# A third PSUM bank for the score maxima, and a rearranged start-up: separate row-clearing semaphores, one clear and one set-up wait moved

A Trainium2 kernel in raw Bass, reviewed for correctness before it was run.

## The reference

~~~python
import numpy as np
import jax
import jax.numpy as jnp
def _softmax(x, axis=-1):
    return jax.nn.softmax(x, axis=axis)
def _gelu(x):
    return jax.nn.gelu(x, approximate=True)
def _silu(x):
    return jax.nn.silu(x)
def _sigmoid(x):
    return jax.nn.sigmoid(x)
def _layernorm(x, axis=-1, eps=1e-05):
    m = jnp.mean(x, axis=axis, keepdims=True)
    v = jnp.var(x, axis=axis, keepdims=True)
    return (x - m) / jnp.sqrt(v + eps)
def _scatter_add(tgt, idx, src, axis=0):
    return tgt.at[idx].add(src)
def _segment_sum(src, seg, n):
    return jax.ops.segment_sum(src, seg, n)
kernel_name = 'mk_seq_preln_d1_jaxref_r8_27d99e'
def setup_inputs(seed: int=0):
    np.random.seed(seed)
    _w = jnp.asarray
    def _L0_attn_setup():
        import jax, jax.numpy as jnp
        import numpy as np
        HIDDEN = 128
        HEADS = 16
        HEAD = HIDDEN // HEADS
        def _ternary_weight(key, shape):
            g = jax.random.normal(key, shape, dtype=jnp.float32)
            return jnp.where(jnp.abs(g) < 0.6, 0.0, jnp.sign(g)).astype(jnp.float32)
        def _tlin(x, w, s, b):
            return jnp.einsum('bsh,oh->bso', x, w) * s + b
        key = jax.random.key(seed)
        ks = jax.random.split(key, 10)
        x = jax.random.normal(ks[0], (2, 256, HIDDEN), dtype=jnp.float32)
        d = {'x': x}
        names = ['q', 'k', 'v', 'o']
        for i, n in enumerate(names):
            d[f'w_{n}'] = _ternary_weight(ks[1 + i], (HIDDEN, HIDDEN))
            d[f's_{n}'] = jnp.float32(0.02)
            d[f'b_{n}'] = jax.random.normal(ks[5 + i], (HIDDEN,), dtype=jnp.float32) * 0.02
        return d
    _L0_attn_in = _L0_attn_setup()
    def _L0_ffn_setup():
        import jax, jax.numpy as jnp
        import numpy as np
        NUM_TRUE = 8
        NUM_NULL = 2
        NUM_EXPERTS = NUM_TRUE + NUM_NULL
        TOP_K = 2
        key = jax.random.key(seed)
        k0, k1, k2 = jax.random.split(key, 3)
        B, S, D = (4, 256, 128)
        inputs = jax.random.normal(k0, (B, S, D), dtype=jnp.float32)
        gate_w = jax.random.normal(k1, (NUM_EXPERTS, D), dtype=jnp.float32) * 0.02
        gate_b = jnp.zeros((NUM_EXPERTS,), dtype=jnp.float32)
        expert_w = jax.random.normal(k2, (NUM_TRUE, D, D), dtype=jnp.float32) * 0.02
        expert_b = jnp.zeros((NUM_TRUE, D), dtype=jnp.float32)
        return {'inputs': inputs, 'gate_w': gate_w, 'gate_b': gate_b, 'expert_w': expert_w, 'expert_b': expert_b}
    _L0_ffn_in = _L0_ffn_setup()
    _d = {'L0_attn_x': _L0_attn_in['x'], 'L0_attn_w_q': _L0_attn_in['w_q'], 'L0_attn_s_q': _L0_attn_in['s_q'], 'L0_attn_b_q': _L0_attn_in['b_q'], 'L0_attn_w_k': _L0_attn_in['w_k'], 'L0_attn_s_k': _L0_attn_in['s_k'], 'L0_attn_b_k': _L0_attn_in['b_k'], 'L0_attn_w_v': _L0_attn_in['w_v'], 'L0_attn_s_v': _L0_attn_in['s_v'], 'L0_attn_b_v': _L0_attn_in['b_v'], 'L0_attn_w_o': _L0_attn_in['w_o'], 'L0_attn_s_o': _L0_attn_in['s_o'], 'L0_attn_b_o': _L0_attn_in['b_o'], 'L0_ffn_gate_w': _L0_ffn_in['gate_w'], 'L0_ffn_gate_b': _L0_ffn_in['gate_b'], 'L0_ffn_expert_w': _L0_ffn_in['expert_w'], 'L0_ffn_expert_b': _L0_ffn_in['expert_b']}
    _x0 = _d['L0_attn_x']
    _d['L0_attn_x'] = jax.random.normal(jax.random.fold_in(jax.random.key(seed), 1), (8, 512, 128), dtype=_x0.dtype)
    del _x0
    return _d
def reference(L0_attn_x, L0_attn_w_q, L0_attn_s_q, L0_attn_b_q, L0_attn_w_k, L0_attn_s_k, L0_attn_b_k, L0_attn_w_v, L0_attn_s_v, L0_attn_b_v, L0_attn_w_o, L0_attn_s_o, L0_attn_b_o, L0_ffn_gate_w, L0_ffn_gate_b, L0_ffn_expert_w, L0_ffn_expert_b):
    def _L0_attn_ref(x, w_q, s_q, b_q, w_k, s_k, b_k, w_v, s_v, b_v, w_o, s_o, b_o):
        import jax, jax.numpy as jnp
        import numpy as np
        HIDDEN = 128
        HEADS = 16
        HEAD = HIDDEN // HEADS
        def _ternary_weight(key, shape):
            g = jax.random.normal(key, shape, dtype=jnp.float32)
            return jnp.where(jnp.abs(g) < 0.6, 0.0, jnp.sign(g)).astype(jnp.float32)
        def _tlin(x, w, s, b):
            return jnp.einsum('bsh,oh->bso', x, w) * s + b
        B, S, H = x.shape
        def split_heads(t):
            return t.reshape(B, S, HEADS, HEAD).transpose(0, 2, 1, 3)
        q = split_heads(_tlin(x, w_q, s_q, b_q))
        k = split_heads(_tlin(x, w_k, s_k, b_k))
        v = split_heads(_tlin(x, w_v, s_v, b_v))
        scores = jnp.einsum('bhqd,bhkd->bhqk', q, k) / jnp.sqrt(jnp.float32(HEAD))
        attn = jax.nn.softmax(scores, axis=-1)
        ctx = jnp.einsum('bhqk,bhkd->bhqd', attn, v)
        ctx = ctx.transpose(0, 2, 1, 3).reshape(B, S, H)
        return _tlin(ctx, w_o, s_o, b_o)
    def _L0_ffn_ref(inputs, gate_w, gate_b, expert_w, expert_b):
        import jax, jax.numpy as jnp
        import numpy as np
        NUM_TRUE = 8
        NUM_NULL = 2
        NUM_EXPERTS = NUM_TRUE + NUM_NULL
        TOP_K = 2
        D = inputs.shape[-1]
        x = inputs.reshape(-1, D)
        gate_logits = x @ gate_w.T + gate_b
        gate_probs = jax.nn.softmax(gate_logits, axis=-1)
        weights, selected = jax.lax.top_k(gate_probs, TOP_K)
        true_mask = selected < NUM_TRUE
        true_weights = weights * true_mask
        denom = true_weights.sum(axis=-1, keepdims=True)
        denom = jnp.where(denom > 0, denom, jnp.ones_like(denom))
        norm_w = (true_weights / denom).astype(x.dtype)
        one_hot = jax.nn.one_hot(selected, NUM_EXPERTS, dtype=norm_w.dtype)
        combine_w = jnp.einsum('tk,tke->te', norm_w, one_hot)[:, :NUM_TRUE]
        expert_out = jnp.einsum('td,edh->teh', x, expert_w) + expert_b[None, :, :]
        out = jnp.einsum('te,teh->th', combine_w, expert_out)
        return out.reshape(inputs.shape[:-1] + (out.shape[-1],))
    x = L0_attn_x
    x = x + _L0_attn_ref(_layernorm(x, axis=-1), L0_attn_w_q, L0_attn_s_q, L0_attn_b_q, L0_attn_w_k, L0_attn_s_k, L0_attn_b_k, L0_attn_w_v, L0_attn_s_v, L0_attn_b_v, L0_attn_w_o, L0_attn_s_o, L0_attn_b_o)
    x = x + _L0_ffn_ref(_layernorm(x, axis=-1), L0_ffn_gate_w, L0_ffn_gate_b, L0_ffn_expert_w, L0_ffn_expert_b)
    return x
_drawn_inputs = setup_inputs
def setup_inputs(seed=0):
    import zlib
    import numpy as np
    out = dict(_drawn_inputs(seed))
    spreads = {'L0_ffn_gate_b': (0.0, 0.1), 'L0_ffn_expert_b': (0.0, 0.1)}
    factors = {'L0_attn_w_q': 8.0,
     'L0_attn_b_q': 8.0,
     'L0_attn_w_k': 8.0,
     'L0_attn_b_k': 8.0,
     'L0_attn_w_v': 7.414,
     'L0_attn_b_v': 8.0,
     'L0_attn_w_o': 6.257}
    for name, (base, spread) in spreads.items():
        noise = np.random.default_rng([zlib.crc32(name.encode()), seed]).standard_normal(out[name].shape)
        drawn = base * np.exp(spread * noise) if base else spread * noise
        out[name] = jnp.asarray(drawn.astype(out[name].dtype))
    for name, factor in factors.items():
        out[name] = (out[name] * factor).astype(out[name].dtype)
    return out
~~~

## The kernel before

This version passed the check below.

~~~python
from contextlib import ExitStack
import numpy as np
import concourse.bass as bass
from concourse import mybir
F32 = mybir.dt.float32
BF16 = mybir.dt.bfloat16
ALU = mybir.AluOpType
ACT = mybir.ActivationFunctionType
AX_X = mybir.AxisListType.X
P = 128
EPS = 1e-5
HEADS, HD = 16, 8
TOPW = 10
NE = 8
ROWS_QK = 6 * HD
ROW_MAX = P - 3
SLOTS = 64
GATE_STEPS = 22
W_DMAS = 5
POOL_SETUP_EB = 10
DVE_SETUP = 2
LOADS = 12
BF16_ONES = float(np.array([0x3F803F80], np.uint32).view(np.float32)[0])
Q_TERMS = (0, 0, 0, 1, 1, 2)
K_TERMS = (0, 1, 2, 0, 1, 0)
TASKS = (
    (5, "rows1", "A"), (7, "xn_t", "F"), (8, "ctx3", "T"), (9, "q", "F"), (11, "k", "F"),
    (13, "ctx_t", "T"), (14, "v", "F"), (16, "proj", "T"), (21, "rows2", "A"), (23, "ctx0", "A"),
    (28, "xn2_t", "T"), (31, "logits", "T"), (37, "rows3", "A"), (39, "ctx1", "A"),
    (43, "e0a", "T"), (45, "e0b", "T"), (47, "e1a", "T"), (49, "e1b", "T"), (51, "e2a", "T"),
    (52, "e2b", "T"), (54, "rows0", "F"), (56, "ctx2", "A"), (58, "e3a", "T"), (60, "e3b", "T"),
)
DESK = {name: n % 2 for n, (_, name, _) in enumerate(TASKS)}
PE_SLOT = {slot: name for slot, name, _ in TASKS}
WHO = {name: who for _, name, who in TASKS}
W_QK, W_V, W_O, W_GATE, W_END = 0, 2 * P, 3 * P, 4 * P, 4 * P + TOPW
V_BV, V_BO, V_BG, V_SCALES, V_END = 0, 4 * P, 5 * P, 5 * P + TOPW, 5 * P + TOPW + 4
def build(nc, x, weights, experts, vectors, qk_biases, expert_b, out):
    B, S, D = x.shape
    QT = S // P
    assert D == P and S == 512 and HEADS * HD == D and experts.shape[1] == NE * D
    def present(b):
        return {"A": 0 <= b < B, "F": b + 1 < B, "T": b >= 1}
    def uses(b, desk):
        return sum(present(b)[who] for _, name, who in TASKS if DESK[name] == desk)
    def place(b, name, inner):
        desk = DESK[name]
        first = 1 if inner else b
        here = present(first)
        n = sum(uses(bb, desk) for bb in range(-1, first))
        for _, other, who in TASKS:
            if other == name:
                break
            n += here[who] and DESK[other] == desk
        return n + (b - 1) * uses(1, desk) if inner else n
    ctx = ExitStack()
    with ctx:
        def sb(name, shape, dt=F32):
            return ctx.enter_context(nc.sbuf_tensor(name, shape, dt))
        def ps(name):
            return ctx.enter_context(nc.psum_tensor(name, [P, 512], F32))
        def sem(name):
            return ctx.enter_context(nc.semaphore(name))
        st_bank = [ps(f"st_bank{i}") for i in range(2)]
        s_bank = [ps(f"s_bank{i}") for i in range(2)]
        pv_bank = ps("pv_bank")
        desk_bank = [ps(f"desk_bank{i}") for i in range(2)]
        identity = sb("identity", [P, P])
        identity_bf = sb("identity_bf", [P, P], BF16)
        w_all = sb("w_all", [P, W_END])
        w_qk_t = w_all[:, W_QK:W_V].rearrange("i (n o) -> i n o", n=2)
        w_v_t = w_all[:, W_V:W_O]
        w_o_t = w_all[:, W_O:W_GATE]
        gate_t = w_all[:, W_GATE:W_END]
        w_exp = sb("w_exp", [P, NE * P])
        vec_all = sb("vec_all", [P, V_END])
        b_v_all = vec_all[:, V_BV:V_BO]
        b_o_all = vec_all[:, V_BO:V_BG]
        gate_b_all = vec_all[:, V_BG:V_SCALES]
        scales = vec_all[:, V_SCALES:V_END]
        eb_rows = sb("eb_rows", [3, NE * P], BF16)
        ones3 = sb("ones3", [3, P], BF16)
        qk_scale = sb("qk_scale", [P, 2])
        qk_bias_nat = sb("qk_bias_nat", [P, 2])
        qk_bias = sb("qk_bias", [P, 2])
        neg_half = sb("neg_half", [P, QT])
        zeros = sb("zeros", [P, QT, 4])
        order = sb("order", [P, QT, TOPW])
        x_all = sb("x_all", [P, B * QT, P])
        stats = sb("stats", [P, QT, 6])
        mean_var = sb("mean_var", [P, QT, 2])
        var_eps = sb("var_eps", [P, QT])
        rstd = sb("rstd", [P, QT])
        x_centred = sb("x_centred", [P, QT, P])
        xn = sb("xn", [P, QT, P])
        xn_t = sb("xn_t", [P, S])
        qk_full = sb("qk_full", [P, 2, S])
        qk_rest = sb("qk_rest", [P, 2, S])
        qk_parts = sb("qk_parts", [P, 2, 3, S], BF16)
        q_rows = [sb(f"q_rows{i}", [P, HEADS, S], BF16) for i in range(2)]
        k_rows = [sb(f"k_rows{i}", [P, HEADS, S], BF16) for i in range(2)]
        v_ones = [sb(f"v_ones{i}", [P, QT, HEADS, 32]) for i in range(2)]
        neg_max = sb("neg_max", [P, 2, QT, 4])
        neg_rest = sb("neg_rest", [P, QT, 4])
        max_parts = sb("max_parts", [P, 2, QT, 12], BF16)
        max_rows = sb("max_rows", [12, 2, S], BF16)
        probs = sb("probs", [P, 8, S])
        ctx_raw = sb("ctx_raw", [P, 2, S])
        inv_sum = sb("inv_sum", [P, QT, 4])
        ctx_tok = sb("ctx_tok", [P, QT, P])
        ctx_t = sb("ctx_t", [P, S])
        x_bias = sb("x_bias", [P, QT, P])
        x1 = sb("x1", [P, QT, P])
        stats2 = sb("stats2", [P, QT, 6])
        mean_var2 = sb("mean_var2", [P, QT, 2])
        var_eps2 = sb("var_eps2", [P, QT])
        rstd2 = sb("rstd2", [P, QT])
        x1_centred = sb("x1_centred", [P, QT, P])
        xn2 = sb("xn2", [P, QT, P])
        xn2_t = sb("xn2_t", [P, S])
        logits = sb("logits", [P, QT, TOPW])
        g4 = sb("g4", [P, 10, QT])
        g10 = sb("g10", [P, 10, QT, TOPW])
        true_w = sb("true_w", [P, QT, NE])
        chosen = sb("chosen", [P, QT, NE])
        combine_w = sb("combine_w", [P, QT, NE])
        prod = sb("prod", [P, 2, NE, P])
        eb_row = prod[0:1, 0, :, :].rearrange("p e d -> p (e d)")
        eb_rest = prod[0:1, 1, :, :].rearrange("p e d -> p (e d)")
        eb_parts = sb("eb_parts", [1, 3, NE * P], BF16)
        sum4 = sb("sum4", [P, 4, P])
        sum2 = sb("sum2", [P, 2, P])
        sum1 = sb("sum1", [P, P])
        y = sb("y", [P, QT, P])
        w_loaded = sem("w_loaded")
        x0_loaded = sem("x0_loaded")
        x_loaded = sem("x_loaded")
        pool_setup = sem("pool_setup")
        dve_setup = sem("dve_setup")
        eb_loaded = sem("eb_loaded")
        rows_cleared = sem("rows_cleared")
        filled = [sem("desk0_filled"), sem("desk1_filled")]
        emptied = [sem("desk0_emptied"), sem("desk1_emptied")]
        ln1 = sem("ln1")
        ln1_centred = sem("ln1_centred")
        xn_ready = sem("xn_ready")
        qk_split = sem("qk_split")
        rows_qk = sem("rows_qk")
        s_filled = sem("s_filled")
        max_done = sem("max_done")
        max_split = sem("max_split")
        rows_max = sem("rows_max")
        st_filled = sem("st_filled")
        exp_done = sem("exp_done")
        pv_done = sem("pv_done")
        pv_taken = sem("pv_taken")
        inv_done = sem("inv_done")
        xb_ready = sem("xb_ready")
        x1_ready = sem("x1_ready")
        ln2 = sem("ln2")
        ln2_centred = sem("ln2_centred")
        xn2_ready = sem("xn2_ready")
        gate = sem("gate")
        gate_exp = sem("gate_exp")
        mixed = sem("mixed")
        y_free = sem("y_free")
        block = ctx.enter_context(nc.Block())
        def wait(eng, semaphore, count):
            if not (isinstance(count, int) and count <= 0):
                eng.wait_ge(semaphore, count)
        def wait_filled(eng, b, name, inner):
            wait(eng, filled[DESK[name]], place(b, name, inner) + 1)
        def wait_emptied(eng, b, name, inner):
            wait(eng, emptied[DESK[name]], place(b, name, inner) + 1)
        def bodies(eng, body):
            body(-1, 1, False)
            body(0, 0, False)
            with eng.Fori(1, B - 2, 2) as b:
                body(b, 1, True)
                body(b + 1, 0, True)
            body(B - 1, 1, False)
            body(B, 0, False)
        def clear_rows(eng, par):
            eng.memset(q_rows[par][:, :, :].bitcast(F32), 0.0).then_inc(rows_cleared, 1)
            eng.memset(k_rows[par][:, :, :].bitcast(F32), BF16_ONES).then_inc(rows_cleared, 1)
        def parts_of(b, inner):
            return (True, True, True) if inner else tuple(present(b)[w] for w in "AFT")
        @block.sync
        def _(sync):
            x_v = x.rearrange("b (p t) d -> p b (t d)", p=P)
            out_v = out.rearrange("b (p t) d -> p b (t d)", p=P)
            sync.dma_start(x_all[:, 0:QT, :], x_v[:, 0, :]).then_inc(x0_loaded, 16)
            sync.dma_start(w_all[:, :], weights).then_inc(w_loaded, 16)
            sync.dma_start(vec_all[:, :], vectors.partition_broadcast(P)).then_inc(w_loaded, 16)
            sync.dma_start(qk_bias_nat[:, :], qk_biases).then_inc(w_loaded, 16)
            sync.dma_start(eb_row, expert_b.rearrange("(a e) h -> a (e h)", a=1)).then_inc(w_loaded, 16)
            sync.dma_start(w_exp[:, :], experts).then_inc(w_loaded, 16)
            for b in range(1, B):
                sync.dma_start(x_all[:, b * QT:(b + 1) * QT, :], x_v[:, b, :]).then_inc(x_loaded, 16)
            sync.wait_ge(pool_setup, POOL_SETUP_EB)
            sync.dma_start(eb_rows[:, :], eb_parts[:, :, :]).then_inc(eb_loaded, 16)
            def put_max_rows(b, g, par, inner):
                name = f"rows{g}"
                wait_emptied(sync, b - (g == 0), name, inner)
                sync.dma_start(q_rows[par][ROW_MAX:P, 4 * g:4 * g + 4, :], max_rows[:, g % 2, :]).then_inc(rows_max, 16)
            def body(b, par, inner):
                A, F, T = parts_of(b, inner)
                if A:
                    put_max_rows(b, 1, par, inner)
                if F:
                    wait(sync, st_filled, SLOTS * b)
                    if not inner:
                        wait(sync, rows_cleared, 2 * (b + 2) if b < 1 else 4)
                    for n, (rows, terms) in enumerate(((q_rows[1 - par], Q_TERMS), (k_rows[1 - par], K_TERMS))):
                        wait(sync, qk_split, 6 * (b + 1) + 3 * n + 3)
                        for t, part in enumerate(terms):
                            sync.dma_start(rows[HD * t:HD * t + HD, :, :], qk_parts[:, n, part, :]).then_inc(rows_qk, 16)
                if A:
                    put_max_rows(b, 2, par, inner)
                    put_max_rows(b, 3, par, inner)
                if F:
                    put_max_rows(b + 1, 0, 1 - par, inner)
                if T:
                    wait(sync, mixed, 1 + 16 * b)
                    sync.dma_start(out_v[:, bass.ds(b - 1, 1), :], y[:, :, :].rearrange("p (a t) d -> p a (t d)", a=1))\
                        .then_inc(y_free, 16)
            bodies(sync, body)
            sync.wait_ge(y_free, 16 * (B + 1))
        @block.gpsimd
        def _(pool):
            pool.memset(identity[:, :], 0.0).then_inc(pool_setup, 1)
            pool.wait_ge(pool_setup, 1)
            pool.affine_select(out=identity[:, :], in_=identity[:, :], compare_op=ALU.not_equal, fill=1.0,
                               base=0, pattern=[[-1, P]], channel_multiplier=1).then_inc(pool_setup, 1)
            pool.wait_ge(pool_setup, 2)
            pool.tensor_copy(identity_bf[:, :], identity[:, :]).then_inc(pool_setup, 1)
            pool.wait_ge(w_loaded, W_DMAS * 16)
            pool.tensor_copy(eb_parts[:, 0, :], eb_row).then_inc(pool_setup, 1)
            pool.wait_ge(pool_setup, 4)
            pool.tensor_tensor(eb_parts[:, 1, :], eb_row, eb_parts[:, 0, :], ALU.subtract)\
                .then_inc(pool_setup, 1)
            pool.tensor_tensor(eb_rest, eb_row, eb_parts[:, 0, :], ALU.subtract)\
                .then_inc(pool_setup, 1)
            pool.wait_ge(pool_setup, 6)
            pool.tensor_tensor(eb_parts[:, 2, :], eb_rest, eb_parts[:, 1, :], ALU.subtract)\
                .then_inc(pool_setup, 1)
            pool.memset(ones3[:, :], 1.0).then_inc(pool_setup, 1)
            for n in range(TOPW):
                last = pool.memset(order[:, :, n:n + 1], float(TOPW - n))
            last.then_inc(pool_setup, 1)
            pool.wait_ge(pool_setup, 9)
            pool.memset(zeros[:, :, :], 0.0)
            pool.memset(neg_half[:, :], -0.5).then_inc(pool_setup, 1)
            pool.wait_ge(pool_setup, 10)
            def split_max(b, g):
                n = 4 * b + g
                r = g % 2
                whole = neg_max[:, r, :, :]
                def part(k):
                    return max_parts[:, r, :, 4 * k:4 * k + 4]
                wait(pool, max_done, 16 * (n + 1))
                pool.tensor_tensor(part(0), whole, zeros[:, :, :], ALU.add).then_inc(max_split, 1)
                pool.wait_ge(max_split, 4 * n + 1)
                pool.tensor_tensor(part(1), whole, part(0), ALU.subtract).then_inc(max_split, 1)
                pool.tensor_tensor(neg_rest[:, :, :], whole, part(0), ALU.subtract).then_inc(max_split, 1)
                pool.wait_ge(max_split, 4 * n + 3)
                pool.tensor_tensor(part(2), neg_rest[:, :, :], part(1), ALU.subtract).then_inc(max_split, 1)
            def per_token(v):
                return v.unsqueeze(2).to_broadcast([P, QT, P])
            def mix(b, t):
                n = 1 + 16 * (b - 1) + 4 * t
                if t == 0:
                    wait(pool, y_free, 16 * b)
                pool.tensor_tensor(sum4[:, :, :], prod[:, t % 2, 0:4, :], prod[:, t % 2, 4:8, :], ALU.add).then_inc(mixed, 1)
                pool.wait_ge(mixed, n + 1)
                pool.tensor_tensor(sum2[:, :, :], sum4[:, 0:2, :], sum4[:, 2:4, :], ALU.add).then_inc(mixed, 1)
                pool.wait_ge(mixed, n + 2)
                pool.tensor_tensor(sum1[:, :], sum2[:, 0, :], sum2[:, 1, :], ALU.add).then_inc(mixed, 1)
                pool.wait_ge(mixed, n + 3)
                pool.tensor_tensor(y[:, t, :], sum1[:, :], x1[:, t, :], ALU.add).then_inc(mixed, 1)
            def body(b, par, inner):
                A, F, T = parts_of(b, inner)
                if not inner and b == 0:
                    pool.wait_ge(x_loaded, 16 * (B - 1))
                if A:
                    split_max(b, 1)
                if F:
                    wait(pool, ln1, 3 * (b + 1) + 2)
                    pool.tensor_tensor(x_centred[:, :, :], x_all[:, bass.ts(b + 1, QT), :],
                                       per_token(mean_var[:, :, 0]), ALU.subtract).then_inc(ln1_centred, 1)
                    wait(pool, ln1, 3 * (b + 1) + 3)
                    pool.tensor_tensor(rstd[:, :], var_eps[:, :], neg_half[:, :], ALU.pow).then_inc(ln1_centred, 1)
                    wait(pool, ln1_centred, 2 * (b + 2))
                    pool.tensor_tensor(xn[:, :, :], x_centred[:, :, :], per_token(rstd[:, :]), ALU.mult)\
                        .then_inc(xn_ready, 1)
                if T:
                    pool.tensor_tensor(x_bias[:, :, :], x_all[:, bass.ts(b - 1, QT), :],
                                       b_o_all.unsqueeze(1).to_broadcast([P, QT, P]), ALU.add)\
                        .then_inc(xb_ready, 1)
                if F:
                    for n, name in enumerate("qk"):
                        c = 6 * (b + 1) + 3 * n
                        wait_emptied(pool, b, name, inner)
                        pool.tensor_tensor(qk_parts[:, n, 1, :], qk_full[:, n, :], qk_parts[:, n, 0, :],
                                           ALU.subtract).then_inc(qk_split, 1)
                        pool.tensor_tensor(qk_rest[:, n, :], qk_full[:, n, :], qk_parts[:, n, 0, :],
                                           ALU.subtract).then_inc(qk_split, 1)
                        pool.wait_ge(qk_split, c + 2)
                        pool.tensor_tensor(qk_parts[:, n, 2, :], qk_rest[:, n, :], qk_parts[:, n, 1, :],
                                           ALU.subtract).then_inc(qk_split, 1)
                if not inner and b == -1:
                    clear_rows(pool, 1)
                if A:
                    split_max(b, 2)
                if T:
                    wait(pool, ln2, 3 * (b - 1) + 2)
                    pool.tensor_tensor(x1_centred[:, :, :], x1[:, :, :],
                                       per_token(mean_var2[:, :, 0]), ALU.subtract).then_inc(ln2_centred, 1)
                    wait(pool, ln2, 3 * (b - 1) + 3)
                    pool.tensor_tensor(rstd2[:, :], var_eps2[:, :], neg_half[:, :], ALU.pow).then_inc(ln2_centred, 1)
                    wait(pool, ln2_centred, 2 * b)
                    pool.tensor_tensor(xn2[:, :, :], x1_centred[:, :, :], per_token(rstd2[:, :]), ALU.mult)\
                        .then_inc(xn2_ready, 1)
                if A:
                    split_max(b, 3)
                for t in range(QT):
                    if T:
                        wait_emptied(pool, b, f"e{t}b", inner)
                        mix(b, t)
                    if F and t == 0:
                        split_max(b + 1, 0)
            pool.memset(sum1[:, :], 0.0).then_inc(mixed, 1)
            pool.memset(y[:, :, :], 0.0).then_inc(y_free, 16)
            pool.wait_ge(x0_loaded, 16)
            bodies(pool, body)
        @block.scalar
        def _(act):
            def take_pv(b, g):
                n = 4 * b + g
                wait(act, pv_done, 4 * n + 4)
                act.copy(ctx_raw[:, g % 2, :], pv_bank[:, :]).then_inc(pv_taken, 1)
            def take_rows(b, name, inner):
                g = int(name[-1])
                wait_filled(act, b, name, inner)
                act.copy(max_rows[:, g % 2, :], desk_bank[DESK[name]][0:12, 0:S // 2].bitcast(BF16))\
                    .then_inc(emptied[DESK[name]], 1)
            def take(b, name, dst, inner):
                wait_filled(act, b, name, inner)
                act.copy(dst[:, :], desk_bank[DESK[name]][:, :]).then_inc(emptied[DESK[name]], 1)
            def body(b, par, inner):
                A, F, T = parts_of(b, inner)
                for s in range(SLOTS):
                    if A:
                        a = SLOTS * b + s
                        wait(act, st_filled, a + 1)
                        if s % 4 == 0:
                            wait(act, pv_done, 16 * b + s // 4 - 1)
                        act.activation(probs[:, s % 8, :], st_bank[s % 2][:, :], ACT.Exp).then_inc(exp_done, 1)
                    if s == 5 and T:
                        take_pv(b - 1, 3)
                    if s == 6 and A:
                        take_rows(b, "rows1", inner)
                    if s == 8 and F:
                        take(b, "xn_t", xn_t, inner)
                    if s in (10, 12) and F:
                        n, name = (0, "q") if s == 10 else (1, "k")
                        bank = desk_bank[DESK[name]]
                        wait_filled(act, b, name, inner)
                        act.activation(qk_parts[:, n, 0, :], bank[:, :], ACT.Identity,
                                       scale=qk_scale[:, n:n + 1], bias=qk_bias[:, n:n + 1])
                        act.activation(qk_full[:, n, :], bank[:, :], ACT.Identity,
                                       scale=qk_scale[:, n:n + 1], bias=qk_bias[:, n:n + 1])\
                            .then_inc(emptied[DESK[name]], 1)
                    if s == 14 and T:
                        take(b, "ctx_t", ctx_t, inner)
                    if s == 21 and A:
                        take_pv(b, 0)
                    if s == 22 and A:
                        take_rows(b, "rows2", inner)
                    if s == 29 and T:
                        take(b, "xn2_t", xn2_t, inner)
                    if s == 35 and T:
                        wait(act, gate, GATE_STEPS * (b - 1) + 2)
                        act.activation(g10[:, 1, :, :], g10[:, 0, :, :], ACT.Exp).then_inc(gate_exp, 1)
                    if s == 37 and A:
                        take_pv(b, 1)
                    if s == 38 and A:
                        take_rows(b, "rows3", inner)
                    if s == 53 and A:
                        take_pv(b, 2)
                    if s == 55 and F:
                        take_rows(b, "rows0", inner)
            act.wait_ge(dve_setup, DVE_SETUP)
            bodies(act, body)
        @block.vector
        def _(dve):
            for i in range(2):
                nc.vector.memset(v_ones[i][:, :, :, HD + 1:32], 0.0)
                last = nc.vector.memset(v_ones[i][:, :, :, HD:HD + 1], 1.0)
            last.then_inc(dve_setup, 1)
            clear_rows(nc.vector, 0)
            dve.wait_ge(w_loaded, W_DMAS * 16)
            root = float(1.0 / np.sqrt(np.float32(HD)))
            nc.vector.tensor_scalar(qk_scale[:, 0:1], scales[:, 0:1], root, None, ALU.mult)
            nc.vector.tensor_copy(qk_scale[:, 1:2], scales[:, 1:2])
            nc.vector.tensor_scalar(qk_bias[:, 0:1], qk_bias_nat[:, 0:1], root, None, ALU.mult)
            nc.vector.tensor_copy(qk_bias[:, 1:2], qk_bias_nat[:, 1:2]).then_inc(dve_setup, 1)
            dve.wait_ge(pool_setup, POOL_SETUP_EB)
            dve.wait_ge(x0_loaded, 16)
            def norm_ctx(b, g, body_b, inner):
                n, name = 4 * b + g, f"ctx{g}"
                wait_filled(dve, body_b, name, inner)
                bank = desk_bank[DESK[name]][:, :].rearrange("p (t c k) -> p t c k", t=QT, k=32)
                nc.vector.reciprocal(inv_sum[:, :, :], bank[:, :, :, HD]).then_inc(inv_done, 1)
                wait(dve, inv_done, n + 1)
                nc.vector.tensor_tensor(
                    ctx_tok[:, :, 32 * g:32 * g + 32].rearrange("p t (c d) -> p t c d", d=HD),
                    bank[:, :, :, 0:HD], inv_sum[:, :, :].unsqueeze(3).to_broadcast([P, QT, 4, HD]),
                    ALU.mult).then_inc(emptied[DESK[name]], 1)
            def weigh(b, t, half, inner):
                name = f"e{t}{'ab'[half]}"
                wait_filled(dve, b, name, inner)
                if t >= 2 and half == 0:
                    wait(dve, mixed, 1 + 16 * (b - 1) + 4 * (t - 1))
                nc.vector.tensor_tensor(
                    prod[:, t % 2, 4 * half:4 * half + 4, :],
                    desk_bank[DESK[name]][:, :].rearrange("p (e d) -> p e d", e=4),
                    combine_w[:, t, 4 * half:4 * half + 4].unsqueeze(2).to_broadcast([P, 4, P]),
                    ALU.mult).then_inc(emptied[DESK[name]], 1)
            WEIGH = {46: (0, 0), 47: (0, 1), 49: (1, 0), 51: (1, 1), 53: (2, 0), 54: (2, 1), 60: (3, 0), 62: (3, 1)}
            def body(b, par, inner):
                A, F, T = parts_of(b, inner)
                def step(n, instruction):
                    instruction.then_inc(gate, 1)
                def after(n):
                    wait(dve, gate, GATE_STEPS * (b - 1) + n)
                def wide(v):
                    return v.unsqueeze(2).to_broadcast([P, QT, TOPW])
                V = nc.vector
                if not inner and b == 0:
                    dve.wait_ge(x_loaded, 16 * (B - 1))
                for s in range(SLOTS):
                    if s == 1 and F:
                        wait(dve, ln1, 3 * (b + 1) + 1)
                    if s == 20 and T:
                        wait(dve, ln2, 3 * (b - 1) + 1)
                    if (A if s < 32 else F):
                        u = SLOTS * b + s + 32
                        g, t, c = (s // 16 + 2) % 4, s % 16 // 4, s % 4
                        wait(dve, s_filled, u + 1)
                        V.reduce_max(neg_max[:, g % 2, t, c:c + 1], s_bank[s % 2][:, :], AX_X,
                                     negate=True).then_inc(max_done, 1)
                    if s == 0 and F:
                        for t in range(QT):
                            last = V.bn_stats(stats[:, t, :], x_all[:, bass.ts((b + 1) * QT + t, 1), :]
                                              .rearrange("p a d -> p (a d)"))
                        last.then_inc(ln1, 1)
                    if s == 1 and F:
                        for t in range(QT):
                            last = V.bn_aggr(mean_var[:, t, :], stats[:, t, :])
                        last.then_inc(ln1, 1)
                    if s == 2 and F:
                        wait(dve, ln1, 3 * (b + 1) + 2)
                        V.tensor_scalar(var_eps[:, :], mean_var[:, :, 1], EPS, None, ALU.add).then_inc(ln1, 1)
                    if s == 10 and T:
                        norm_ctx(b - 1, 3, b, inner)
                    if s == 15 and F:
                        wait_filled(dve, b, "v", inner)
                        V.scalar_tensor_tensor(
                            out=v_ones[1 - par][:, :, :, 0:HD].rearrange("p t h d -> p (t h) d"),
                            in0=desk_bank[DESK["v"]][:, :].rearrange("p (a d) -> p a d", d=HD),
                            scalar=scales[:, 2:3], in1=b_v_all.rearrange("p (a d) -> p a d", d=HD),
                            op0=ALU.mult, op1=ALU.add).then_inc(emptied[DESK["v"]], 1)
                    if s == 18 and T:
                        wait_filled(dve, b, "proj", inner)
                        wait(dve, xb_ready, b)
                        wait(dve, mixed, 1 + 16 * (b - 1))
                        V.scalar_tensor_tensor(
                            out=x1[:, :, :].rearrange("p t d -> p (t d)"), in0=desk_bank[DESK["proj"]][:, :],
                            scalar=scales[:, 3:4], in1=x_bias[:, :, :].rearrange("p t d -> p (t d)"),
                            op0=ALU.mult, op1=ALU.add).then_inc(emptied[DESK["proj"]], 1)
                    if s == 19 and T:
                        wait_emptied(dve, b, "proj", inner)
                        for t in range(QT):
                            last = V.bn_stats(stats2[:, t, :], x1[:, t, :])
                        last.then_inc(ln2, 1)
                    if s == 20 and T:
                        for t in range(QT):
                            last = V.bn_aggr(mean_var2[:, t, :], stats2[:, t, :])
                        last.then_inc(ln2, 1)
                    if s == 21 and T:
                        wait(dve, ln2, 3 * (b - 1) + 2)
                        V.tensor_scalar(var_eps2[:, :], mean_var2[:, :, 1], EPS, None, ALU.add).then_inc(ln2, 1)
                    if s == 25 and A:
                        norm_ctx(b, 0, b, inner)
                    if s == 32 and T:
                        wait_filled(dve, b, "logits", inner)
                        V.tensor_tensor(logits[:, :, :],
                                        desk_bank[DESK["logits"]][:, 0:QT * TOPW].rearrange("p (t e) -> p t e", e=TOPW),
                                        gate_b_all.unsqueeze(1).to_broadcast([P, QT, TOPW]),
                                        ALU.add).then_inc(emptied[DESK["logits"]], 1)
                    if s == 33 and T:
                        wait_emptied(dve, b, "logits", inner)
                        step(1, V.reduce_max(g4[:, 0, :], logits[:, :, :], AX_X, negate=True))
                        after(1)
                        step(2, V.tensor_tensor(g10[:, 0, :, :], logits[:, :, :], wide(g4[:, 0, :]), ALU.add))
                    if s == 37 and T:
                        wait(dve, gate_exp, b)
                        step(3, V.reduce_sum(g4[:, 1, :], g10[:, 1, :, :], AX_X))
                        after(3)
                        step(4, V.reciprocal(g4[:, 2, :], g4[:, 1, :]))
                    if s == 38 and T:
                        after(4)
                        step(5, V.tensor_tensor(g10[:, 2, :, :], g10[:, 1, :, :], wide(g4[:, 2, :]), ALU.mult))
                        after(5)
                        step(6, V.reduce_max(g4[:, 3, :], g10[:, 2, :, :], AX_X))
                    if s == 39 and T:
                        after(6)
                        step(7, V.tensor_tensor(g10[:, 3, :, :], g10[:, 2, :, :], wide(g4[:, 3, :]), ALU.subtract))
                        after(7)
                        step(8, V.scalar_tensor_tensor(out=g10[:, 4, :, :], in0=g10[:, 3, :, :], scalar=0.0,
                                                       in1=order[:, :, :], op0=ALU.is_ge, op1=ALU.mult))
                    if s == 40 and T:
                        after(8)
                        step(9, V.reduce_max(g4[:, 4, :], g10[:, 4, :, :], AX_X))
                        after(9)
                        step(10, V.tensor_tensor(g10[:, 5, :, :], g10[:, 4, :, :], wide(g4[:, 4, :]), ALU.is_equal))
                    if s == 41 and T:
                        after(10)
                        step(11, V.scalar_tensor_tensor(out=g10[:, 6, :, :], in0=g10[:, 5, :, :], scalar=-2.0,
                                                        in1=g10[:, 2, :, :], op0=ALU.mult, op1=ALU.add))
                        after(11)
                        step(12, V.reduce_max(g4[:, 5, :], g10[:, 6, :, :], AX_X))
                    if s == 41 and A:
                        norm_ctx(b, 1, b, inner)
                    if s == 42 and T:
                        after(12)
                        step(13, V.tensor_tensor(g10[:, 7, :, :], g10[:, 6, :, :], wide(g4[:, 5, :]), ALU.subtract))
                        after(13)
                        step(14, V.scalar_tensor_tensor(out=g10[:, 8, :, :], in0=g10[:, 7, :, :], scalar=0.0,
                                                        in1=order[:, :, :], op0=ALU.is_ge, op1=ALU.mult))
                    if s == 43 and T:
                        after(14)
                        step(15, V.reduce_max(g4[:, 6, :], g10[:, 8, :, :], AX_X))
                        after(15)
                        step(16, V.tensor_tensor(g10[:, 9, :, :], g10[:, 8, :, :], wide(g4[:, 6, :]), ALU.is_equal))
                        after(16)
                        step(17, V.tensor_tensor(chosen[:, :, :], g10[:, 5, :, 0:NE], g10[:, 9, :, 0:NE], ALU.add))
                    if s == 44 and T:
                        after(17)
                        step(18, V.tensor_tensor(true_w[:, :, :], g10[:, 2, :, 0:NE], chosen[:, :, :], ALU.mult))
                        after(18)
                        step(19, V.reduce_sum(g4[:, 7, :], true_w[:, :, :], AX_X))
                        after(19)
                        step(20, V.scalar_tensor_tensor(out=g4[:, 8, :], in0=g4[:, 7, :], scalar=0.0,
                                                        in1=g4[:, 7, :], op0=ALU.is_le, op1=ALU.add))
                    if s == 45 and T:
                        after(20)
                        step(21, V.reciprocal(g4[:, 9, :], g4[:, 8, :]))
                        after(21)
                        step(22, V.tensor_tensor(combine_w[:, :, :], true_w[:, :, :],
                                                 g4[:, 9, :].unsqueeze(2).to_broadcast([P, QT, NE]), ALU.mult))
                    if s == 46 and T:
                        after(22)
                    if s in WEIGH and T:
                        weigh(b, *WEIGH[s], inner)
                    if s == 58 and A:
                        norm_ctx(b, 2, b, inner)
            bodies(dve, body)
        @block.tensor
        def _(pe):
            T_ = nc.tensor
            pe.wait_ge(pool_setup, POOL_SETUP_EB)
            pe.wait_ge(w_loaded, W_DMAS * 16)
            pe.wait_ge(dve_setup, DVE_SETUP)
            pe.wait_ge(eb_loaded, 16)
            def scores_t(b, s, par):
                g, t, c = s // 16, s % 16 // 4, s % 4
                if s % 16 == 0:
                    wait(pe, rows_max, 16 * (4 * b + g + 1))
                wait(pe, exp_done, SLOTS * b + s - 1)
                T_.matmul(st_bank[s % 2][:, :], k_rows[par][:, 4 * g + c, P * t:P * t + P], q_rows[par][:, 4 * g + c, :],
                          start=True, stop=True).then_inc(st_filled, 1)
            def scores(b, s, par):
                u = SLOTS * b + s + 32
                g, t, c = (s // 16 + 2) % 4, s % 16 // 4, s % 4
                if s == 32:
                    wait(pe, rows_qk, 16 * LOADS * (b + 2))
                wait(pe, max_done, u - 1)
                T_.matmul(s_bank[s % 2][:, :], q_rows[par][0:ROW_MAX, 4 * g + c, P * t:P * t + P],
                          k_rows[par][0:ROW_MAX, 4 * g + c, :],
                          start=True, stop=True).then_inc(s_filled, 1)
            def values(b, n, par):
                g, t = n // 4, n % 4
                wait(pe, exp_done, SLOTS * b + 4 * n + 4)
                if t == 0:
                    wait(pe, pv_taken, 4 * b + g)
                for c in range(4):
                    last = T_.matmul(pv_bank[32 * c:32 * c + 32, :], v_ones[par][:, t, 4 * g + c, :],
                                     probs[:, 4 * (n % 2) + c, :], start=t == 0, stop=t == QT - 1)
                last.then_inc(pv_done, 1)
            def task(b, name, par, inner):
                desk, bank = DESK[name], desk_bank[DESK[name]]
                wait(pe, emptied[desk], place(b, name, inner))
                if name.startswith("rows"):
                    g = int(name[-1])
                    n = 4 * (b + (g == 0)) + g
                    wait(pe, max_split, 4 * n + 4)
                    rows = bank[0:12, 0:S // 2].bitcast(BF16)
                    for t in range(QT):
                        last = T_.transpose(rows[:, P * t:P * t + P], max_parts[:, g % 2, t, :], identity_bf[:, :])
                elif name == "xn_t":
                    wait(pe, xn_ready, b + 2)
                    for t in range(QT):
                        last = T_.transpose(bank[:, P * t:P * t + P], xn[:, t, :], identity[:, :])
                elif name in "qk":
                    wait_emptied(pe, b, "xn_t", inner)
                    last = T_.matmul(bank[:, :], w_qk_t[:, "qk".index(name), :], xn_t[:, :], start=True, stop=True)
                elif name == "v":
                    for t in range(QT):
                        last = T_.matmul(bank[:, P * t:P * t + P], xn_t[:, P * t:P * t + P], w_v_t,
                                         start=True, stop=True)
                elif name in ("ctx0", "ctx1", "ctx2", "ctx3"):
                    g = int(name[-1])
                    wait(pe, pv_taken, 4 * (b - (g == 3)) + g + 1)
                    for t in range(QT):
                        last = T_.transpose(bank[:, P * t:P * t + P], ctx_raw[:, g % 2, P * t:P * t + P],
                                            identity[:, :])
                elif name == "ctx_t":
                    wait_emptied(pe, b, "ctx3", inner)
                    for t in range(QT):
                        last = T_.transpose(bank[:, P * t:P * t + P], ctx_tok[:, t, :], identity[:, :])
                elif name == "proj":
                    wait_emptied(pe, b, "ctx_t", inner)
                    for t in range(QT):
                        last = T_.matmul(bank[:, P * t:P * t + P], ctx_t[:, P * t:P * t + P], w_o_t,
                                         start=True, stop=True)
                elif name == "xn2_t":
                    wait(pe, xn2_ready, b)
                    for t in range(QT):
                        last = T_.transpose(bank[:, P * t:P * t + P], xn2[:, t, :], identity[:, :])
                elif name == "logits":
                    wait_emptied(pe, b, "xn2_t", inner)
                    for t in range(QT):
                        last = T_.matmul(bank[:, TOPW * t:TOPW * t + TOPW], xn2_t[:, P * t:P * t + P], gate_t,
                                         start=True, stop=True)
                else:
                    t, half = int(name[1]), "ab".index(name[2])
                    T_.matmul(bank[:, :], xn2_t[:, P * t:P * t + P],
                              w_exp[:, 512 * half:512 * half + 512], start=True, stop=False)
                    last = T_.matmul(bank[:, :], ones3[:, :], eb_rows[:, 512 * half:512 * half + 512],
                                     start=False, stop=True)
                last.then_inc(filled[desk], 1)
            def body(b, par, inner):
                here = dict(zip("AFT", parts_of(b, inner)))
                for s in range(SLOTS):
                    if here["A"]:
                        scores_t(b, s, par)
                    if s < 32 and here["A"]:
                        scores(b, s, par)
                    if s >= 32 and here["F"]:
                        scores(b, s, 1 - par)
                    if s % 4 == 3:
                        if s > 3 and here["A"]:
                            values(b, s // 4 - 1, par)
                        if s == 3 and here["T"]:
                            values(b - 1, 15, 1 - par)
                    if s in PE_SLOT and here[WHO[PE_SLOT[s]]]:
                        task(b, PE_SLOT[s], par, inner)
            bodies(pe, body)
def kernel(**inputs):
    import concourse.bacc as _bacc
    from concourse.bass_utils import run_bass_kernel_spmd as _run
    a = {name[3:]: np.asarray(v) for name, v in inputs.items()}
    qk_order = np.arange(P).reshape(HEADS, HD).T.ravel()
    weights = np.concatenate([a["attn_w_q"].T[:, qk_order], a["attn_w_k"].T[:, qk_order], a["attn_w_v"].T,
                              a["attn_w_o"].T, a["ffn_gate_w"].T], axis=1)
    scalars = [a[f"attn_s_{n}"].reshape(1) for n in "qkvo"]
    arrays = {
        "x": a["attn_x"],
        "weights": weights,
        "experts": a["ffn_expert_w"].transpose(1, 0, 2).reshape(P, NE * P),
        "vectors": np.concatenate([np.tile(a["attn_b_v"], 4), a["attn_b_o"], a["ffn_gate_b"]] + scalars),
        "qk_biases": np.stack([a["attn_b_q"][qk_order], a["attn_b_k"][qk_order]], axis=1),
        "expert_b": a["ffn_expert_b"],
    }
    arrays = {name: np.ascontiguousarray(v) for name, v in arrays.items()}
    nc = _bacc.Bacc("TRN2", target_bir_lowering=False, num_devices=1)
    args = [nc.dram_tensor(name, v.shape, mybir.dt.from_np(v.dtype), kind="ExternalInput").ap()
            for name, v in arrays.items()]
    args.append(nc.dram_tensor("layer_out", arrays["x"].shape, F32, kind="ExternalOutput").ap())
    build(nc, *args)
    return _run(nc, [arrays], core_ids=[0]).results[0]["layer_out"]
~~~

## The change

The score matmuls that feed the row maxima get three PSUM banks in rotation instead of two, so TensorE can run one score tile further ahead of VectorE's `reduce_max`. Where the 64-slot numbering wraps and the rotation restarts, the wait is tightened. Start-up is shortened as well: VectorE begins the first layer norm before it clears `q_rows[0]` and `k_rows[0]`, and it no longer waits for the Pool set-up until body 0. Each parity of the row buffers gets its own cleared semaphore, so SyncE waits only for the pair it is about to fill.

~~~diff
--- before.py
+++ after.py
@@ -61,9 +61,9 @@
             return ctx.enter_context(nc.psum_tensor(name, [P, 512], F32))
         def sem(name):
             return ctx.enter_context(nc.semaphore(name))
         st_bank = [ps(f"st_bank{i}") for i in range(2)]
-        s_bank = [ps(f"s_bank{i}") for i in range(2)]
+        s_bank = [ps(f"s_bank{i}") for i in range(3)]
         pv_bank = ps("pv_bank")
         desk_bank = [ps(f"desk_bank{i}") for i in range(2)]
         identity = sb("identity", [P, P])
         identity_bf = sb("identity_bf", [P, P], BF16)
@@ -137,9 +137,9 @@
         x_loaded = sem("x_loaded")
         pool_setup = sem("pool_setup")
         dve_setup = sem("dve_setup")
         eb_loaded = sem("eb_loaded")
-        rows_cleared = sem("rows_cleared")
+        rows_cleared = [sem(f"rows_cleared{i}") for i in range(2)]
         filled = [sem("desk0_filled"), sem("desk1_filled")]
         emptied = [sem("desk0_emptied"), sem("desk1_emptied")]
         ln1 = sem("ln1")
         ln1_centred = sem("ln1_centred")
@@ -180,10 +180,10 @@
                 body(b + 1, 0, True)
             body(B - 1, 1, False)
             body(B, 0, False)
         def clear_rows(eng, par):
-            eng.memset(q_rows[par][:, :, :].bitcast(F32), 0.0).then_inc(rows_cleared, 1)
-            eng.memset(k_rows[par][:, :, :].bitcast(F32), BF16_ONES).then_inc(rows_cleared, 1)
+            eng.memset(q_rows[par][:, :, :].bitcast(F32), 0.0).then_inc(rows_cleared[par], 1)
+            eng.memset(k_rows[par][:, :, :].bitcast(F32), BF16_ONES).then_inc(rows_cleared[par], 1)
         def parts_of(b, inner):
             return (True, True, True) if inner else tuple(present(b)[w] for w in "AFT")
         @block.sync
         def _(sync):
@@ -209,9 +209,9 @@
                     put_max_rows(b, 1, par, inner)
                 if F:
                     wait(sync, st_filled, SLOTS * b)
                     if not inner:
-                        wait(sync, rows_cleared, 2 * (b + 2) if b < 1 else 4)
+                        wait(sync, rows_cleared[1 - par], 2)
                     for n, (rows, terms) in enumerate(((q_rows[1 - par], Q_TERMS), (k_rows[1 - par], K_TERMS))):
                         wait(sync, qk_split, 6 * (b + 1) + 3 * n + 3)
                         for t, part in enumerate(terms):
                             sync.dma_start(rows[HD * t:HD * t + HD, :, :], qk_parts[:, n, part, :]).then_inc(rows_qk, 16)
@@ -397,16 +397,14 @@
             for i in range(2):
                 nc.vector.memset(v_ones[i][:, :, :, HD + 1:32], 0.0)
                 last = nc.vector.memset(v_ones[i][:, :, :, HD:HD + 1], 1.0)
             last.then_inc(dve_setup, 1)
-            clear_rows(nc.vector, 0)
             dve.wait_ge(w_loaded, W_DMAS * 16)
             root = float(1.0 / np.sqrt(np.float32(HD)))
             nc.vector.tensor_scalar(qk_scale[:, 0:1], scales[:, 0:1], root, None, ALU.mult)
             nc.vector.tensor_copy(qk_scale[:, 1:2], scales[:, 1:2])
             nc.vector.tensor_scalar(qk_bias[:, 0:1], qk_bias_nat[:, 0:1], root, None, ALU.mult)
             nc.vector.tensor_copy(qk_bias[:, 1:2], qk_bias_nat[:, 1:2]).then_inc(dve_setup, 1)
-            dve.wait_ge(pool_setup, POOL_SETUP_EB)
             dve.wait_ge(x0_loaded, 16)
             def norm_ctx(b, g, body_b, inner):
                 n, name = 4 * b + g, f"ctx{g}"
                 wait_filled(dve, body_b, name, inner)
@@ -437,8 +435,9 @@
                 def wide(v):
                     return v.unsqueeze(2).to_broadcast([P, QT, TOPW])
                 V = nc.vector
                 if not inner and b == 0:
+                    dve.wait_ge(pool_setup, POOL_SETUP_EB)
                     dve.wait_ge(x_loaded, 16 * (B - 1))
                 for s in range(SLOTS):
                     if s == 1 and F:
                         wait(dve, ln1, 3 * (b + 1) + 1)
@@ -447,9 +446,9 @@
                     if (A if s < 32 else F):
                         u = SLOTS * b + s + 32
                         g, t, c = (s // 16 + 2) % 4, s % 16 // 4, s % 4
                         wait(dve, s_filled, u + 1)
-                        V.reduce_max(neg_max[:, g % 2, t, c:c + 1], s_bank[s % 2][:, :], AX_X,
+                        V.reduce_max(neg_max[:, g % 2, t, c:c + 1], s_bank[s % 3][:, :], AX_X,
                                      negate=True).then_inc(max_done, 1)
                     if s == 0 and F:
                         for t in range(QT):
                             last = V.bn_stats(stats[:, t, :], x_all[:, bass.ts((b + 1) * QT + t, 1), :]
@@ -461,8 +460,10 @@
                         last.then_inc(ln1, 1)
                     if s == 2 and F:
                         wait(dve, ln1, 3 * (b + 1) + 2)
                         V.tensor_scalar(var_eps[:, :], mean_var[:, :, 1], EPS, None, ALU.add).then_inc(ln1, 1)
+                    if s == 2 and not inner and b == -1:
+                        clear_rows(V, 0)
                     if s == 10 and T:
                         norm_ctx(b - 1, 3, b, inner)
                     if s == 15 and F:
                         wait_filled(dve, b, "v", inner)
@@ -585,10 +586,10 @@
                 u = SLOTS * b + s + 32
                 g, t, c = (s // 16 + 2) % 4, s % 16 // 4, s % 4
                 if s == 32:
                     wait(pe, rows_qk, 16 * LOADS * (b + 2))
-                wait(pe, max_done, u - 1)
-                T_.matmul(s_bank[s % 2][:, :], q_rows[par][0:ROW_MAX, 4 * g + c, P * t:P * t + P],
+                wait(pe, max_done, u if s == 0 else u - 2)
+                T_.matmul(s_bank[s % 3][:, :], q_rows[par][0:ROW_MAX, 4 * g + c, P * t:P * t + P],
                           k_rows[par][0:ROW_MAX, 4 * g + c, :],
                           start=True, stop=True).then_inc(s_filled, 1)
             def values(b, n, par):
                 g, t = n // 4, n % 4
~~~

## The check

The check is the build for the chip, then a run in the instruction-level simulator with its race detector on. The run must end, and the outputs must be finite and agree with the reference within bounds. The ways it can end:

A. it passes
B. a data race: two accesses to the same memory (SBUF, PSUM or DRAM) that nothing orders, a PSUM bank conflict among them
C. a semaphore race: a wait that different increments can meet, or an increment or clear that is not ordered with a wait and can change what the wait sees
D. deadlock or hang: instructions wait on each other for ever, whether the build finds the cycle, the simulator stops, or the run times out
E. NaN or inf turns up in an output or on the way
F. wrong values: finite, but they differ from the reference by more than the check allows
G. a read of memory that was never written or still holds another tile's data, or an access out of bounds
H. the build refuses the kernel: no space, an operand or instruction that the hardware rules do not allow, or a check of the builder such as low-precision accumulation
I. the chip stops the program with an error

## The review, before the run

**Bank rotation (largest risk).** TensorE writes `s_bank[s % 3]` and VectorE reads `s_bank[s % 3]` under `wait(dve, s_filled, u + 1)`. The running index `u` covers slots 32..63 of one body and then 0..31 of the next.
- Inside a run, the previous user of a bank is index u-3. The wait `u - 2` means reductions 0..u-3 are done, which is exact.
- 64 is not a multiple of 3, so slot 63 (bank 0) is followed by slot 0 (bank 0). The wait there is `u`, so slot 63's reduction is done.
- Slot 1 uses bank 1, last used by slot 61 (u-4). Slot 2 uses bank 2, last used by slot 62 (u-4). Both are covered by u-2.
- Slot 31 to 32 is continuous: slot 32 uses bank 2, last used by slot 29.
- First trip: body -1, s=32 gives u=0. Counts -2, -1 and 0 are skipped for three fresh banks, and u=3 waits for 1.
- In `Fori`, `s` is a Python integer, so every body repeats the same pattern, and slot 0 repairs the restart each time.

**Space.** 2 + 3 + 1 + 2 = 8 tensors of 2 KiB per partition. The Trainium skill's page "PSUM — Partial Sum Buffer" gives 8 banks, so it fits exactly. VectorE and TensorE stay on different banks unless the semaphore orders them.

**Looser `max_done` wait, indirect users.** `neg_max` and `max_parts` have two slots, one per group parity. The writer of group n+2 is held back by TensorE's program order: `rows{g}` waits `max_split` 4n+4, and that task precedes the first score of group n+2. The pairs are rows0 at 54 before slot 0, rows1 at 5 before 16, rows2 at 21 before 32, and rows3 at 37 before 48. None of this depends on u-1 against u-2.

**Tighter wait at slot 0, deadlock.** It needs VectorE's reduction at slot 63 of the previous body. That reduction needs its own score (already issued), e3b (task slot 60), and Pool mixes that do not wait on TensorE's next body. There is no cycle. The old code needed the same reduction one slot later.

**Clearing parity 0.** VectorE now clears in body -1 at s=2, after `var_eps`. Two increments go to `rows_cleared[0]`. SyncE in body -1 has par=1 and waits for `rows_cleared[1 - par]`, index 0, count 2, before its loads and before `put_max_rows(0, 0, ...)`. Body 0 waits on index 1, raised twice by Pool in body -1. Body B-1 has no F, and the inner bodies come after both waits. Each semaphore has one producer, so no foreign increment can meet a wait.

**Least trusted place.** The old clear preceded the second `dve_setup` increment, so TensorE's wait covered it directly. Now the first three score matmuls (s=32..34) are ordered after the clear only through `rows_cleared[0]`, SyncE, the 12 loads and `wait(pe, rows_qk, 16 * LOADS * (b + 2))` = 192. SyncE issues those loads after its wait, so the chain is complete, rows 48..124 included.

**Moved `pool_setup` wait.** In body -1 VectorE touches `x_all`, `stats`, `mean_var`, `var_eps`, `q_rows`/`k_rows`, `v_ones`, `vec_all`, `s_bank`, `desk_bank` and `neg_max`. Pool's set-up writes none of these. The real dependants are `order` and `prod` (aliased by `eb_row` and `eb_rest`). VectorE uses them only under T, from b=1, after the wait in body 0. `x0_loaded` and `w_loaded` are still waited for before the bodies.

**Checked and safe.** `dve_setup` still reaches 2. `pool_setup` reaches 10. `ln1` still rises three per body. `v_ones` reuse is ordered by the `v` task after `values(b - 1, 15)`. `V` is bound before the new call. Each score matmul writes its whole bank with `start=True`, so nothing unwritten is read. Arithmetic, dtypes and SBUF sizes are unchanged.

Chances: A 92%, B 3%, C 1%, D 1%, E 0.5%, F 1%, G 0.5%, H 1%, I 0%.

Forecast: A.

## The result

The version passed the check.

## An earlier try

An earlier version of this change failed with a semaphore race:

~~~text
SemaphoreRace: Pool (I-283) increments semaphore 106:rows_cleared from 2 to 3 and is not ordered after SP (I-68)'s wait for it >= 2, which can be met by DVE (I-2010) (incremented it to 1), DVE (I-2011) (incremented it to 2) and also by DVE (I-2010) (incremented it to 1) and this update: on hardware the wait may pass after either.
~~~

From that version to this one:

~~~diff
--- before.py
+++ after.py
@@ -138,7 +138,7 @@
         pool_setup = sem("pool_setup")
         dve_setup = sem("dve_setup")
         eb_loaded = sem("eb_loaded")
-        rows_cleared = sem("rows_cleared")
+        rows_cleared = [sem(f"rows_cleared{i}") for i in range(2)]
         filled = [sem("desk0_filled"), sem("desk1_filled")]
         emptied = [sem("desk0_emptied"), sem("desk1_emptied")]
         ln1 = sem("ln1")
@@ -181,8 +181,8 @@
             body(B - 1, 1, False)
             body(B, 0, False)
         def clear_rows(eng, par):
-            eng.memset(q_rows[par][:, :, :].bitcast(F32), 0.0).then_inc(rows_cleared, 1)
-            eng.memset(k_rows[par][:, :, :].bitcast(F32), BF16_ONES).then_inc(rows_cleared, 1)
+            eng.memset(q_rows[par][:, :, :].bitcast(F32), 0.0).then_inc(rows_cleared[par], 1)
+            eng.memset(k_rows[par][:, :, :].bitcast(F32), BF16_ONES).then_inc(rows_cleared[par], 1)
         def parts_of(b, inner):
             return (True, True, True) if inner else tuple(present(b)[w] for w in "AFT")
         @block.sync
@@ -210,7 +210,7 @@
                 if F:
                     wait(sync, st_filled, SLOTS * b)
                     if not inner:
-                        wait(sync, rows_cleared, 2 * (b + 2) if b < 1 else 4)
+                        wait(sync, rows_cleared[1 - par], 2)
                     for n, (rows, terms) in enumerate(((q_rows[1 - par], Q_TERMS), (k_rows[1 - par], K_TERMS))):
                         wait(sync, qk_split, 6 * (b + 1) + 3 * n + 3)
                         for t, part in enumerate(terms):
@@ -436,6 +436,7 @@
                     return v.unsqueeze(2).to_broadcast([P, QT, TOPW])
                 V = nc.vector
                 if not inner and b == 0:
+                    dve.wait_ge(pool_setup, POOL_SETUP_EB)
                     dve.wait_ge(x_loaded, 16 * (B - 1))
                 for s in range(SLOTS):
                     if s == 1 and F:
~~~

## Which parts matter

Each of these was run through the same check:

- the change without its part at lines 465 to 590 (from `if s == 10 and T:`) of the kernel before: deadlocked ("DeadlockException: Deadlock detected! / simulate(): machine quiescent with 66 timeline(s) still parked — deadlock: /   core 0 I-2013: parked on SemWait { wait: SyncWait { sync_type: semaphore, id: 117, ant_name: Some("s_filled"), wait_mode: sem_ge_imm, wait_value: Some(1), wait_reg: None }, receive_overhead_ns: 7 }")

## Why

**The split semaphore.** The earlier try decides this place. It had one `rows_cleared`, with VectorE's clear already in body -1. Its tool message names the SP wait for `>= 2` and says that wait can be met by both DVE increments, or by the first DVE increment together with the Pool one.

The old kernel was safe with one semaphore because of an order that the move destroyed. There, `clear_rows(nc.vector, 0)` preceded the second `dve_setup` increment, and TensorE waited for `dve_setup` before any task. Pool's `clear_rows(pool, 1)` comes after `wait_emptied(pool, b, name, inner)` for `k`, which needs TensorE. So both VectorE increments came before either Pool increment.

After the move, VectorE clears after its third `ln1` increment of body -1. Pool reaches its own clear through `ln1`, TensorE and ScalarE, and nothing on that path waits for VectorE's clear.

The passing version gives each parity its own semaphore. Body -1 has `par` 1, so `wait(sync, rows_cleared[1 - par], 2)` reads index 0, raised only by VectorE's two memsets. Body 0 reads index 1, raised only by Pool's two.

**The clear against the loads and the scores.** SP's wait for 2 precedes its 12 load DMAs. TensorE's `wait(pe, rows_qk, 16 * LOADS * (b + 2))` is 192 at b = -1 and precedes the first score matmul.

The run with a part left out bears on this. The named line range covers the new `clear_rows(V, 0)` call and the changed lines in `scores`. With the set-up call also gone, nothing clears parity 0.

In code order:
- SP stands at its `rows_cleared` wait, before the loads.
- TensorE stands at `rows_qk` at slot 32, before the first score.
- VectorE stands at `wait(dve, s_filled, u + 1)` at slot 32, where u is -64 + 32 + 32 = 0.

SP waits for an increment that no instruction makes, TensorE waits for SP, and VectorE waits for TensorE. The printed wait on `s_filled` for 1 agrees. The other two are read from the code, since the message prints only one parked timeline.

**The bank rotation.** Within a run of slots, bank `s % 3` was last used three indices earlier. `u - 2` requires reductions 0 to u-3, which is exact. Slot 63 and the following slot 0 both use bank 0, because 64 is not a multiple of 3. There `u if s == 0` requires reduction u-1, which is slot 63's. Slots 1 and 2 reuse banks last used four indices back.

Using `u - 2` at slot 0 as well would let TensorE overwrite slot 63's scores before or during their reduction. That slip was not run. Nor was a mismatch between the `% 3` of the writer and of the reader: the run above stopped before any score was issued.

**The maxima behind the rotation.** `neg_max` and `max_parts` hold two groups. TensorE's `rows` tasks at slots 54, 5, 21 and 37 wait for `max_split`. They precede the scores of the group that reuses the buffer, at slots 0, 16, 32 and 48. This does not depend on the looser `max_done` wait.

**The moved `pool_setup` wait.** VectorE first uses `order` and `prod` under T, from b = 1, after the wait in body 0. By the code, that wait is also implied. TensorE waits for `pool_setup` before any score, and VectorE waits for `s_filled` in body -1. The earlier try lacked the body-0 wait but stopped at the semaphore race, so leaving it out is not settled by a run.

**Space.** Eight PSUM tensors fill the eight banks, and the build accepted them. Whether the change gains time is not shown.

## On a chip

The pass leaves open whether the chip's timing gains anything from the third bank, and it is no run on hardware; nothing shown measures either. The Trainium skill's page "PSUM — Partial Sum Buffer" says two engines on one bank and quadrant at once raise an error and can give wrong data, so on a chip the kernel relies on the same `max_done` and `s_filled` waits, whose increments the code attaches to the `reduce_max` and matmul instructions themselves.

## The review in hindsight

The forecast was right. Two steps decided it. One was the check that bank 0 serves both slot 63 and slot 0, closed by the wait on `u`. The other was "Each semaphore has one producer, so no foreign increment can meet a wait", which is the property the earlier try lacked.

The "Least trusted place" paragraph named the chain from `rows_cleared[0]` through SyncE and `rows_qk`. By the code, the run without the moved clear stalled from the head of that chain, and the wait its message prints, on `s_filled`, is one step past the chain's end.

One point can be added. The review rightly placed the uses of `order` and `prod` after the `pool_setup` wait in body 0. VectorE's `s_filled` waits in body -1 already put it behind TensorE's own `pool_setup` wait, so that line is not the only protection.

## What to carry to other kernels

When a producer's work moves later and shares a counting semaphore with another engine, check whether the old position ordered the two producers' increments. If the move removes that order, a wait meant for one producer's increments can be met by a mixture. One semaphore per producer removes that mixture, but the path from each clear to the users of its memory still has to be checked. When a clear or set-up call moves, check that its increments still exist and do not themselves depend on the wait they release, because a call deleted in one place and missing in the other can end as a deadlock reported engines away.
